# A change to a kernel

A Trainium2 kernel in raw Bass. Each change is traced through the code before it is run; then its result is given, and at the end why.

## The inputs

From the reference program:

~~~python
kernel_name = 'mk_decoder_postln_d1_seqx_r8_d5aff5'
~~~

The reference program's inputs, by name, type and shape:

~~~text
x: float32 [64, 64, 256]
ctx_2048: float32 [64, 64, 256]
mask_1xSxS2_ff0: float32 [1, 64, 64]
L0_attn_qkv: float32 [256, 768]
L0_attn_o_proj: float32 [256, 256]
L0_attn_gamma: float32 [256]
L0_attn_beta: float32 [256]
L0_xattn_Wq: float32 [256, 2048]
L0_xattn_bq: float32 [2048]
L0_xattn_Wk: float32 [256, 512]
L0_xattn_bk: float32 [512]
L0_xattn_Wv: float32 [256, 512]
L0_xattn_bv: float32 [512]
L0_xattn_Wo: float32 [2048, 256]
L0_xattn_qn_w: float32 [128]
L0_xattn_kn_w: float32 [128]
L0_ffn_gate_w: float32 [64, 256]
L0_ffn_gu_w: float32 [64, 128, 256]
L0_ffn_dp_w: float32 [64, 256, 64]
L0_ffn_sh_gate_w: float32 [64, 256]
L0_ffn_sh_up_w: float32 [64, 256]
L0_ffn_sh_down_w: float32 [256, 64]
L0_ffn_sh_gate1_w: float32 [1, 256]
~~~

## The kernel

This version passes the check below. Parts that the changes do not touch are left out, as marked.

~~~python
from collections import namedtuple
from contextlib import ExitStack
import concourse.bass as bass
from concourse import mybir
F32 = mybir.dt.float32
F32R = mybir.dt.float32r
BF16 = mybir.dt.bfloat16
I32 = mybir.dt.int32
U32 = mybir.dt.uint32
ALU = mybir.AluOpType
ACT = mybir.ActivationFunctionType
AX = mybir.AxisListType
P = 128
B, S, D = 64, 64, 256
C = D // P
# ... lines 16 to 20 left out
EXPERTS, INNER, TOP_K = 64, 64, 8
EPAIRS = EXPERTS // 2 + 1
GROUP = 3
GROUPS = EPAIRS // GROUP
# ... lines 25 to 36 left out
SHARED_STEPS = N // (2 * P)
SPARSE_STEPS = (N * TOP_K // P + EXPERTS) // 2
STEPS = SHARED_STEPS + SPARSE_STEPS
GU_W = EPAIRS * 512 + 256
DP_W = 2 * EPAIRS * D
# ... lines 42 to 50 left out
def decoder(nc, x, ctx, mask, qkv, o_proj, gamma, beta, wq, bq, wk, bk, wv, bv, wo, qn_w, kn_w, router, gate_up,
# ... lines 52 to 68 left out
    with ExitStack() as place:
        dp = place.enter_context(nc.sbuf_tensor("dp", [P, DP_W], F32))
# ... lines 71 to 75 left out
    attention_phase(nc, attention, x, ctx, mask, qkv, o_proj, gamma, beta, wq, bq, wk, bk, wv, bv, wo, qn_w, kn_w,
                    router, x1_d, slot_d, row_d, meta_d, place_d, first_d, bound_d, count, jump, gate_up, down, gu, dp,
# ... lines 78 to 82 left out
    expert_phase(nc, expert, combine, out, slot_d, row_d, meta_d, y_d, shared_d, place_d, first_d, bound_d, count, jump, w8, gu, dp,
# ... lines 84 to 109 left out
def attention_phase(nc, sig, x, ctx, mask, qkv, o_proj, gamma, beta, wq, bq, wk, bk, wv, bv, wo, qn_w, kn_w, router,
                    x1_d, slot_d, row_d, meta_d, place_d, first_d, bound_d, count, jump, gate_up, down, gu, dp,
                    places, rows, slot_of, weights, scattered, xrow):
    with ExitStack() as stack:
        def sb(name, shape, dt=F32):
            return stack.enter_context(nc.sbuf_tensor(name, shape, dt))
# ... lines 116 to 139 left out
        with nc.sbuf_tensor("wo_stage", [P, HEADS * D], F32) as wo_stage:
# ... lines 141 to 197 left out
        before = sb("before", [P, P], BF16)
# ... lines 199 to 217 left out
        def bank(name, n):
            return stack.enter_context(nc.psum_tensor(name, [P, n, 512], F32))
        bank_a, bank_b, bank_c, bank_d, bank_e = bank("bank_a", 2), bank("bank_b", 1), bank("bank_c", 2), \
            bank("bank_d", 2), bank("bank_e", 1)
# ... lines 222 to 260 left out
        def _(sp):
            def load_x(t):
                sp.wait_ge(sig["x_hat"], t)
                sp.dma_start(x_in[:, :], x[bass.ts(t, P), :]).then_inc(sig["x_loaded"], 16)
            def load_ctx(t):
                wait_alone(sp, sig["ctx_lo"], t, sig["sp_held"])
                sp.dma_start(ctx_in[:, :, :], ctx[:, :, bass.ts(t, P)]).then_inc(sig["ctx_loaded"], 16)
            def load_x_residual(t):
                sp.wait_ge(sig["h1_done"], t)
                sp.dma_start(x_res[:, :], x[bass.ts(t, P), :]).then_inc(sig["x_res_loaded"], 16)
            def load_x1_residual(t):
                wait_alone(sp, sig["x1_stored"], 16 * t + 16, sig["sp_held"])
                sp.wait_ge(sig["h2_done"], t)
                sp.dma_start(x1_res[:, :], x1_d[bass.ts(t, P), :]).then_inc(sig["x1_res_loaded"], 16)
            def store_x1(t):
                sp.wait_ge(sig["x1_normed"], t + 1)
                sp.dma_start(x1_d[bass.ts(t, P), :], x1[:, :]).then_inc(sig["x1_stored"], 16)
            def store_row(tile):
# ... lines 279 to 283 left out
                sp.dma_start(row_d[bass.ts(t, P), :], xrow[slot][:, :])\
                    .then_inc(sig[f"row_stored{slot}"], 16)
            def store_meta(t):
                wait_alone(sp, sig["slots_kept"], t + 1, sig["sp_held"])
                sp.wait_ge(sig["route_w"], t + 1)
                sp.dma_start(meta_d[bass.ts(t, P), :], meta[:, :]).then_inc(sig["meta_stored"], 16)
            def load_down():
# ... lines 291 to 295 left out
                own = dp[0:INNER, :].rearrange("p (g a h n) -> p g a h n", g=GROUPS, a=GROUP, h=2)
                for g in range(GROUPS):
                    for h in range(2):
                        sp.dma_start(own[:, g, :, h, :],
                                     down[g, h * INNER:(h + 1) * INNER, :].rearrange("p (a n) -> p a n", a=GROUP))\
                          .then_inc(weights["dp_in"], 16)
                sp.dma_start(dp[INNER:P, 8 * D:9 * D], down[GROUPS - 1, 0:INNER, 2 * D:3 * D])\
# ... lines 303 to 320 left out
            def clear(t):
# ... lines 322 to 325 left out
                elif pages_left:
                    rows = slot_d[bass.ds(FAR_ROW + (t - FAR_FROM) * (FAR_CHUNK * P), FAR_CHUNK * P), :]
# ... lines 328 to 381 left out
        def _(pool):
# ... lines 383 to 465 left out
            def scatter(tile, k):
# ... lines 467 to 472 left out
                nc.gpsimd.indirect_dma_start(
                    out=slot_d[:, :],
                    out_offset=bass.IndirectOffsetOnAxis(ap=xrow[slot][:, SLOT8 + k:SLOT8 + k + 1].bitcast(U32), axis=0),
# ... lines 476 to 497 left out
        def _(pe):
            def transpose_in(target, source):
                for c in range(C):
                    last = nc.tensor.transpose(target[:, c * P:(c + 1) * P], source[:, c * P:(c + 1) * P],
                                               identity[:, :])
                return last
            def product(target, left, right):
                for n, (a, b) in enumerate(PASSES):
                    for c in range(C):
                        last = nc.tensor.matmul(target, left[a][:, c, :], right(b, c), start=(n == 0 and c == 0),
                                                stop=(n == len(PASSES) - 1 and c == C - 1))
                return last
# ... lines 510 to 520 left out
            def self_transpose(t):
                pe.wait_ge(sig["qk_copied"], t + 1)
                pe.wait_ge(sig["v_copied"], t + 1)
                for c in range(2 * C):
                    last = nc.tensor.transpose(bank_a[:, 0, c * P:(c + 1) * P], qk[:, c * P:(c + 1) * P],
                                               identity[:, :])
                last.then_inc(sig["qk_transposed"], 1)
            def self_score(t):
                pe.wait_ge(sig["qkt_copied"], t + 1)
                for c in range(C):
                    last = nc.tensor.matmul(bank_a[:, 1, 0:P], qkt[:, c, :], qkt[:, C + c, :], start=(c == 0),
                                            stop=(c == C - 1))
                last.then_inc(sig["self_scored"], 1)
# ... lines 534 to 537 left out
            def self_attend(t):
                pe.wait_ge(sig["self_pt_copied"], t + 1)
                for c in range(C):
                    last = nc.tensor.matmul(bank_b[:, 0, c * P:(c + 1) * P], v[:, c * P:(c + 1) * P], p1t[:, :],
                                            start=True, stop=True)
                last.then_inc(sig["self_out"], 1)
            def self_output(t):
# ... lines 545 to 547 left out
                for c in range(C):
                    last = nc.tensor.matmul(bank_b[:, 0, 0:D], o1t[:, c, :], o_w[:, c, :], start=(c == 0),
                                            stop=(c == C - 1))
                last.then_inc(sig["self_proj"], 1)
# ... lines 552 to 578 left out
            def query_transpose(t, n):
# ... lines 580 to 585 left out
                for h in range(half):
                    last = nc.tensor.transpose(bank_c[:, h // 4, (h % 4) * P:(h % 4 + 1) * P], q2s[:, n * half + h, :],
                                               identity[:, :])
                last.then_inc(sig["q_transposed"], 1)
            def key_transpose(t):
# ... lines 591 to 595 left out
                for g in range(KV):
                    last = nc.tensor.transpose(bank_e[:, 0, g * P:(g + 1) * P], k2s[:, g, :], identity[:, :])
                last.then_inc(sig["k_transposed"], 1)
            def cross_score(t):
                pe.wait_ge(sig["kt_copied"], t + 1)
                pe.wait_ge(sig["qt_copied"], 2 * t + 2)
                for n in range(2):
                    for p in range(PAIRS):
                        last = nc.tensor.matmul(bank_c[:, n, p * S:(p + 1) * S],
                                                q2t[:, n, 2 * p:2 * p + 2, :].rearrange("p h s -> p (h s)"),
                                                k2t[:, p // 2, n * S:(n + 1) * S], start=True, stop=True)
                    last.then_inc(sig["scored"], 1)
            def cross_probs_transpose(t):
                pe.wait_ge(sig["cross_probs"], t + 1)
                pe.wait_ge(sig["h2_done"], t)
                for p in range(PAIRS):
                    last = nc.tensor.transpose(bank_d[:, p // 4, (p % 4) * P:(p % 4 + 1) * P],
                                               s2[:, p, :, :].rearrange("p a b -> p (a b)"), identity[:, :])
                last.then_inc(sig["cross_pt"], 1)
            def cross_attend(t, m):
# ... lines 616 to 620 left out
                for g in range(2 * m, 2 * m + 2):
                    for n in range(2):
                        last = nc.tensor.matmul(bank_d[:, n, (g % 2) * 256:(g % 2 + 1) * 256],
                                                v2[n * S:(n + 1) * S, g, :], p2t[n * S:(n + 1) * S, 2 * g:2 * g + 2, :],
                                                start=True, stop=True)
                last.then_inc(sig["cross_out"], 1)
            def cross_output(t):
# ... lines 628 to 630 left out
                for n, (a, b) in enumerate(PASSES):
                    for h in range(HEADS):
                        last = nc.tensor.matmul(bank_d[:, 0, 0:D], o2t[a][:, h, :], wo_w[b][:, h, :],
                                                start=(n == 0 and h == 0),
                                                stop=(n == len(PASSES) - 1 and h == HEADS - 1))
                last.then_inc(sig["cross_proj"], 1)
# ... lines 637 to 642 left out
            def route_score(t):
                pe.wait_ge(sig["x2t_copied"], t + 1)
                for c in range(C):
                    last = nc.tensor.matmul(bank_r[:, 0:EXPERTS + 1], x2t[:, c, :], router_w[:, c, :],
                                            start=(c == 0), stop=(c == C - 1))
                last.then_inc(sig["routed"], 1)
# ... lines 649 to 685 left out
        def _(act):
            def copy(done, target, source, start, count):
                act.wait_ge(sig[start], count)
                nc.scalar.activation(target, source, ACT.Copy).then_inc(sig[done], 1)
# ... lines 690 to 728 left out
            def copy_keys(t):
# ... lines 730 to 732 left out
                nc.scalar.activation(flat(k2t[:, :, :]), bank_e[:, 0, :], ACT.Copy, scale=key_scale[:, :])\
# ... lines 734 to 788 left out
        def _(dve):
# ... lines 790 to 1041 left out
            def table_depth():
# ... lines 1043 to 1049 left out
                nc.vector.tensor_scalar(scaled, expert, float(INNER), None, ALU.mult)\
# ... lines 1051 to 1053 left out
                nc.vector.tensor_scalar(by_pair, pair, -float(2 * INNER * GROUP - 1), None, ALU.mult)\
                    .then_inc(sig["row_found"], 1)
                nc.vector.tensor_scalar(by_group, group, float(2 * INNER * GROUP - GROUP), None, ALU.mult)\
# ... lines 1057 to 1061 left out
                nc.vector.scalar_tensor_tensor(rowi[:, :, 1], expert, float(INNER * GROUP), by_group,
                                               ALU.mult, ALU.add).then_inc(sig["depth"], 1)
            def table_rows():
# ... lines 1065 to 1069 left out
                nc.vector.scalar_tensor_tensor(place_of[:, :, 0], pair, 512.0 - 2 * INNER, scaled,
# ... lines 1071 to 1120 left out
                at(c, bias_keys)
                at(c, query_square, 1)
                at(c, query_norm)
                at(c, key_square)
                at(d, cross_out_low, 0)
            def ahead(i):
                if i == 0:
                    dve.wait_ge(sig["causal_made"], 1)
                elif i == 2:
                    dve.wait_ge(sig["small_loaded"], 16 * SMALL)
                    nc.vector.tensor_tensor(qn_c[:, :], qn_c[:, :], kn_c[:, :], ALU.mult)\
                        .then_inc(sig["key_scale_a"], 1)
                    dve.wait_ge(sig["key_scale_a"], 1)
                    nc.vector.tensor_scalar_mul(key_scale[:, :], qn_c[:, :], float(HD) ** -0.5)\
                        .then_inc(sig["key_scale"], 1)
            pipeline(dve, step, ahead=ahead, middle=mid_way)
            for make in (table_counts, table_whole, table_tiles):
                make()
            for k in range(6):
                table_scan(k)
            table_opened()
            for c in range(3):
                table_find(c)
            for make in (table_depth, table_rows, table_starts):
                make()
COMBINE_SIGNALS = """
shared_in rows_in0 rows_in1 rows_in2 rows_in3 rows_in4 weighed gathered chained stats moments var rstd normed constants4
 out_stored0 out_stored1 out_stored2 out_stored3
""".split()
EXPERT_SIGNALS = """
slots_in metas_in
identity_zeroed3 identity_made3 numbered
slots_numbered slots_open
x_in0 x_in1 x_in2 x_in3 x_in4 x_in5 x_in6 x_in7
x_turned x_copied gate_up_done silu_done gated inner_turned inner_copied y_ready y_copied
row_matched row_named row_bounded
y_stored0 y_stored1 y_stored2 y_stored3 y_scattered0 y_scattered1 y_scattered2 y_scattered3
slots_as_float w_matched w_kept w_summed
""".split()
def expert_phase(nc, sig, end, out, slot_d, row_d, meta_d, y_d, shared_d, place_d, first_d, bound_d, count, jump, w8, gu, dp,
                 places, rows, slot_of, weights, scattered, down):
    with ExitStack() as stack:
        def sb(name, shape, dt=F32):
            return stack.enter_context(nc.sbuf_tensor(name, shape, dt))
        LOADS = 5
        BY_PE = 4
        BY_DVE = TOP_K - BY_PE
        results = [sb(f"results{n}", [P, TOP_K, D]) for n in range(LOADS)]
        weighed = [sb(f"weighed{n}", [P, BY_PE, D]) for n in range(3)]
        total = [sb(f"total{n}", [P, D]) for n in range(4)]
        result = [sb(f"result{n}", [P, D]) for n in range(4)]
        sb("down_home_rest", [P, DP_W - (LOADS * TOP_K + 3 * BY_PE + 8) * D])
        shared_late = sb("shared_late", [P, TILES - 2 * KEPT, D])
        sb("gate_up_home_rest", [P, GU_W - (TILES - 2 * KEPT) * D])
        sb("tables_home", [P, 4 * TILE_ROWS + 6 * SPARSE_STEPS])
        stat = sb("stat", [P, 2, 6])
        mv = sb("mv", [P, 4, 2])
        ve = sb("ve", [P, 4])
        rs = sb("rs", [P, 4])
        minus_half = sb("minus_half4", [P, 1])
        identity = sb("identity3", [P, P])
        x_in = [sb(f"x_rows{n}", [P, 2, XW]) for n in range(8)]
        xt = [sb(f"x_turned{n}", [P, 2, C, P]) for n in range(2)]
        silu = [sb(f"silu{n}", [P, 2, INNER]) for n in range(2)]
        inter = [sb(f"inter{n}", [P, 2, INNER]) for n in range(2)]
        inter_t = [sb(f"inter_t{n}", [P, P]) for n in range(2)]
        y = [sb(f"y{n}", [P, 2, D]) for n in range(4)]
        beyond = sb("outside", [P, 2 * SPARSE_STEPS], U32)
        part = sb("part", [P, 1])
        column = sb("column", [P, TOP_K])
        match = [sb(f"match{n}", [P, 2, TOP_K]) for n in range(2)]
        matched = [sb(f"matched{n}", [P, 2]) for n in range(2)]
        named = [sb(f"named{n}", [P, 2], U32) for n in range(2)]
        target = [sb(f"target{n}", [P, 2], U32) for n in range(8)]
        slots = sb("slots", [P, TILES, TOP_K], U32)
        slots_f = slots[:, :, :].bitcast(F32)
        metas = sb("metas", [P, TILES // 2, 2 * EXPERTS])
        shared_kept = sb("shared_kept", [P, 2 * KEPT, D])
        w_match = sb("w_match", [P, TOP_K, EXPERTS])
        def bank(name, n):
# ... lines 1201 to 1207 stand in the diff
            order.append(("sparse", n))
            if n % 11 == 10 and n // 11 < later:
                order.append(("shared", SHARED_FIRST + n // 11))
        META_STEPS, META_TILES = (4, 16, 60, 88), TILES // 4
        steps_of = {step: s for s, step in enumerate(order)}
        def sparse(s):
            return order[s][0] == "sparse"
        def number(s):
            return order[s][1]
        def stays(s):
            return not sparse(s) and number(s) < KEPT
        def y_free(s):
            while s >= 0 and stays(s):
                s -= 4
            if s < 0:
                return None
            uses = sum(order[k][0] == order[s][0] and not stays(k) for k in range(s % 4, s + 1, 4))
            if sparse(s):
                return sig[f"y_scattered{s % 4}"], 32 * uses
            return sig[f"y_stored{s % 4}"], 16 * uses
        def results_loaded(t):
            return end[f"rows_in{t % LOADS}"], 16 * (t // LOADS + 1)
        def rows_loaded(s):
            return sig[f"x_in{s % 8}"], sum(48 if sparse(k) else 16 for k in range(s % 8, s + 1, 8))
        block = stack.enter_context(nc.Block())
        @block.sync
        def _(sp):
            def store_shared(s):
                k = number(s)
                sp.wait_ge(sig["y_copied"], s + 1)
                sp.dma_start(shared_d[2 * P * k:2 * P * (k + 1), :].rearrange("(j p) d -> p j d", p=P),
                             y[s % 4][:, :, :]).then_inc(sig[f"y_stored{s % 4}"], 16)
            def free_rows(s):
                if s >= 8:
                    sp.wait_ge(sig["x_turned"], s - 7)
                    if sparse(s):
                        sp.wait_ge(sig["y_ready"], s - 7)
                    if sparse(s - 8):
                        sp.wait_ge(sig["row_named"], number(s - 8) + 1)
                    else:
                        sp.wait_ge(sig["y_copied"], s - 7)
            def load_shared(s):
                k = number(s)
                free_rows(s)
                sp.dma_start(x_in[s % 8][:, :, :],
                             row_d[2 * P * k:2 * P * (k + 1), :].rearrange("(j p) d -> p j d", p=P))\
                  .then_inc(sig[f"x_in{s % 8}"], 16)
            regs = [sp.alloc_register(f"row_reg{n}") for n in range(4)]
            down_rows = down.rearrange("g p (a n) -> (g p a) n", a=GROUP)
            def load_sparse(s):
                free_rows(s)
                i = 2 * 2 * number(s)
                sp.reg_load(regs, rows[0:1, i:i + 4])
                done = sig[f"x_in{s % 8}"]
                for j in range(2):
                    at = sp.snap(regs[2 * j], min_val=1, max_val=SLOT_ROWS - P)
                    sp.dma_start(x_in[s % 8][:, j, :], slot_d[bass.ds(at, P), :]).then_inc(done, 16)
                at = sp.snap(regs[3], min_val=0, max_val=(GROUPS * P - INNER) * GROUP + GROUP - 1)
                sp.dma_start(dp[INNER:P, s % 8 * D:(s % 8 + 1) * D], down_rows[bass.ds(at, INNER, GROUP), :])\
                  .then_inc(done, 16)
            def load(s):
                if not sparse(s):
                    load_shared(s)
                    return
                if number(s) == 0:
                    sp.wait_ge(weights["tables_in"], 48)
                    for slot in range(2):
                        sp.wait_ge(scattered[slot], 16 * TOP_K * (TILES // 2))
                load_sparse(s)
            for s in range(8):
                load(s)
            for s in range(STEPS):
                if not sparse(s) and not stays(s):
                    store_shared(s)
                if s + 8 < STEPS:
                    load(s + 8)
                if s in META_STEPS:
                    t = META_STEPS.index(s) * META_TILES
                    rows_of = slice(t * P, (t + META_TILES) * P)
                    home = t % (2 * META_TILES)
                    if t >= 2 * META_TILES:
                        sp.wait_ge(sig["w_summed"], t - META_TILES)
                    sp.dma_start(metas[:, home:home + META_TILES, :], meta_d[rows_of, :].rearrange("(t p) e -> p t e", p=P))\
# ... lines 1291 to 1293 left out
            for n in range(4):
                sp.wait_ge(sig[f"y_stored{n}"], 16 * sum(not sparse(s) and not stays(s) for s in range(n, STEPS, 4)))
            sp.wait_ge(sig["gate_up_done"], STEPS)
            for t in range(2 * KEPT, TILES, SHARED_LOAD):
                sp.dma_start(shared_late[:, t - 2 * KEPT:t - 2 * KEPT + SHARED_LOAD, :],
                             shared_d[t * P:(t + SHARED_LOAD) * P, :].rearrange("(t p) d -> p t d", p=P))\
                  .then_inc(end["shared_in"], 16)
            sp.wait_ge(sig["y_ready"], STEPS)
            for n in range(4):
                sp.wait_ge(sig[f"y_scattered{n}"], 32 * sum(sparse(s) for s in range(n, STEPS, 4)))
            def load_results(t):
                if t >= LOADS:
                    sp.wait_ge(end["chained"], BY_DVE * (t - LOADS + 1))
                    sp.wait_ge(end["gathered"], t - LOADS + 1)
                sp.dma_start(results[t % LOADS][:, 0:TOP_K, :].rearrange("p k d -> p (k d)"),
                             y_d[t * P * COLS:(t + 1) * P * COLS, :].rearrange("(p k) d -> p (k d)", k=COLS))\
                  .then_inc(end[f"rows_in{t % LOADS}"], 16)
            for t in range(TILES):
                load_results(t)
        @block.gpsimd
        def _(pool):
            nc.gpsimd.memset(identity[:, :], 0.0).then_inc(sig["identity_zeroed3"], 1)
            pool.wait_ge(sig["identity_zeroed3"], 1)
            nc.gpsimd.affine_select(out=identity[:, :], in_=identity[:, :], compare_op=ALU.not_equal, fill=1.0,
                                    base=0, pattern=[[-1, P]], channel_multiplier=1).then_inc(sig["identity_made3"], 1)
            nc.gpsimd.memset(minus_half[:, :], -0.5).then_inc(end["constants4"], 1)
            def fill(out, pattern, base, step):
                nc.gpsimd.iota(out, pattern, base=base, channel_multiplier=step,
                               allow_small_or_imprecise_dtypes=True).then_inc(sig["numbered"], 1)
            fill(part[:, :], [[0, 1]], 0, 1)
            fill(column[:, :], [[1, TOP_K]], 0, 0)
            def scatter(s):
                n = number(s)
                pool.wait_ge(sig["y_copied"], s + 1)
                pool.wait_ge(sig["row_bounded"], n + 1)
                for j in range(2):
                    nc.gpsimd.indirect_dma_start(
                        out=y_d[:, :],
                        out_offset=bass.IndirectOffsetOnAxis(ap=target[n % 8][:, j:j + 1], axis=0),
                        in_=y[s % 4][:, j, :], in_offset=None, bounds_check=N * COLS - 1, oob_is_err=False)\
                        .then_inc(sig[f"y_scattered{s % 4}"], 16)
            for s in range(STEPS):
                if sparse(s):
                    scatter(s)
            for n in range(4):
                pool.wait_ge(sig[f"y_scattered{n}"], 32 * sum(sparse(s) for s in range(n, STEPS, 4)))
            def root(t):
                pool.wait_ge(end["var"], t + 1)
                nc.gpsimd.tensor_tensor(rs[:, t % 4:t % 4 + 1], ve[:, t % 4:t % 4 + 1], minus_half[:, :], ALU.pow)\
                    .then_inc(end["rstd"], 1)
            pool.wait_ge(end["constants4"], 1)
            for t in range(TILES):
                root(t)
        @block.tensor
        def _(pe):
            regs = [[pe.alloc_register(f"place_reg{n}_{m}") for m in range(3)] for n in range(3)]
            held = {}
            shared_at = (EPAIRS - 1) * 512, EXPERTS * D
            def load_places(s):
                i = 2 * 2 * number(s)
                own = regs[s % 3]
                pe.reg_load(own, places[0:1, i:i + 3])
                held[s] = (pe.snap(own[0], min_val=0, max_val=shared_at[0]),
                           pe.snap(own[1], min_val=0, max_val=shared_at[1]),
                           pe.snap(own[2], min_val=0, max_val=shared_at[0]))
            def turn_x(s):
                pe.wait_ge(*rows_loaded(s))
                if s >= 2:
                    pe.wait_ge(sig["x_copied"], s - 1)
                for j in range(2):
                    for c in range(C):
                        mm = nc.tensor.transpose(bank_x[:, s % 2, (2 * j + c) * P:(2 * j + c + 1) * P],
                                                 x_in[s % 8][:, j, c * P:(c + 1) * P], identity[:, :])
                mm.then_inc(sig["x_turned"], 1)
            def gate_and_up(s):
                if s == 0:
                    pe.wait_ge(weights["gu_in"], 16 * GROUPS)
                if sparse(s):
                    if number(s) == 0:
                        pe.wait_ge(weights["tables_in"], 48)
# ... lines 1374 to 1380 stand in the diff
                        w = gu[:, bass.ds(first + c * P, 512)].rearrange("p (w x) -> p w x", w=2)[:, :, 0:INNER]
                        mm = nc.tensor.matmul(bank_g[:, s % 2, j * P:(j + 1) * P], xt[s % 2][:, j, c, :], w,
                                              start=(c == 0), stop=(c == C - 1))
# ... lines 1384 to 1404 stand in the diff
                if s < STEPS:
                    turn_x(s)
                if 0 <= s - 1 < STEPS:
                    gate_and_up(s - 1)
                if 0 <= s - 2 < STEPS:
                    turn_inner(s - 2)
                if 0 <= s - 3 < STEPS:
                    project(s - 3)
            def gather(t):
                pe.wait_ge(*results_loaded(t))
                if t >= 4:
                    pe.wait_ge(end["chained"], BY_DVE * (t - 4) + 1)
                sums = bank_s[:, t % 4, 0:D]
                if t == 2 * KEPT:
                    pe.wait_ge(end["shared_in"], 16 * (TILES - 2 * KEPT) // SHARED_LOAD)
                shared = shared_kept[:, t, :] if t < 2 * KEPT else shared_late[:, t - 2 * KEPT, :]
                nc.tensor.matmul(sums, identity[:, :], shared, start=True, stop=False)
                for n in range(BY_PE):
                    pe.wait_ge(end["weighed"], BY_PE * t + n + 1)
                    mm = nc.tensor.matmul(sums, identity[:, :], weighed[t % 3][:, n, :], start=False,
                                          stop=(n == BY_PE - 1))
                mm.then_inc(end["gathered"], 1)
            for t in range(TILES):
                gather(t)
        @block.scalar
        def _(act):
            def copy_x(s):
                act.wait_ge(sig["x_turned"], s + 1)
                if s >= 2:
                    act.wait_ge(sig["gate_up_done"], s - 1)
                nc.scalar.activation(xt[s % 2][:, :, :, :].rearrange("p j c n -> p (j c n)"), bank_x[:, s % 2, :],
                                     ACT.Copy).then_inc(sig["x_copied"], 1)
            def gate(s):
                act.wait_ge(sig["gate_up_done"], s + 1)
                if s >= 2:
                    act.wait_ge(sig["gated"], s - 1)
                nc.scalar.activation(silu[s % 2][:, :, :],
                                     bank_g[:, s % 2, 0:2 * P].rearrange("p (j x) -> p j x", j=2)[:, :, 0:INNER],
                                     ACT.Silu).then_inc(sig["silu_done"], 1)
            def copy_inner(s):
# ... lines 1445 to 1451 stand in the diff
                    copy_x(s)
                if 0 <= s - 1 < STEPS:
                    gate(s - 1)
                if 0 <= s - 2 < STEPS:
                    copy_inner(s - 2)
            def weigh(t):
                act.wait_ge(*results_loaded(t))
                if t >= 3:
                    act.wait_ge(end["gathered"], t - 2)
                for n in range(BY_PE):
                    nc.scalar.activation(weighed[t % 3][:, n, :], results[t % LOADS][:, BY_DVE + n, :], ACT.Copy,
                                         scale=w8[:, t, BY_DVE + n:BY_DVE + n + 1]).then_inc(end["weighed"], 1)
            def store(t):
                act.wait_ge(end["normed"], t + 1)
                act.dma_start(out[bass.ts(t, P), :], result[t % 4][:, :]).then_inc(end[f"out_stored{t % 4}"], 16)
            act.wait_ge(sig["w_summed"], TILES)
            for t in range(TILES + 4):
                if t < TILES:
                    weigh(t)
                if t >= 4:
                    store(t - 4)
            for n in range(4):
                act.wait_ge(end[f"out_stored{n}"], 16 * (TILES // 4))
        @block.vector
        def _(dve):
            def table_slots():
                dve.wait_ge(sig["numbered"], 2)
                dve.wait_ge(weights["tables_in"], 48)
                nc.vector.tensor_scalar(slot_of[:, 0, :], slot_of[:, 0, :], part[:, :], None, ALU.add)\
                    .then_inc(sig["slots_numbered"], 1)
                nc.vector.tensor_scalar(slot_of[:, 1, :], slot_of[:, 1, :], part[:, :], None, ALU.is_le)\
                    .then_inc(sig["slots_open"], 1)
                nc.vector.tensor_scalar(slot_of[:, 2, :], slot_of[:, 2, :], part[:, :], None, ALU.is_gt)\
                    .then_inc(sig["slots_open"], 1)
                dve.wait_ge(sig["slots_open"], 2)
                nc.vector.tensor_tensor(slot_of[:, 1, :], slot_of[:, 1, :], slot_of[:, 2, :], ALU.max)\
                    .then_inc(sig["slots_open"], 1)
                dve.wait_ge(sig["slots_open"], 3)
                nc.vector.tensor_scalar(beyond[:, :], slot_of[:, 1, :], float(1 << 20), None, ALU.mult)\
                    .then_inc(sig["slots_open"], 1)
            def match_row(s):
                n = number(s)
                dve.wait_ge(*rows_loaded(s))
                if n == 0:
                    dve.wait_ge(sig["slots_numbered"], 1)
                if n >= 2:
                    dve.wait_ge(sig["row_named"], n - 1)
                for j in range(2):
                    nc.vector.scalar_tensor_tensor(match[n % 2][:, j, :], x_in[s % 8][:, j, SLOT8:SLOT8 + TOP_K].bitcast(U32),
                                                   slot_of[:, 0, 2 * n + j:2 * n + j + 1], column[:, :], ALU.is_equal,
                                                   ALU.mult, accum_out=matched[n % 2][:, j:j + 1])\
                        .then_inc(sig["row_matched"], 1)
            def name_row(s):
                n = number(s)
                dve.wait_ge(sig["row_matched"], 2 * n + 2)
                nc.vector.tensor_tensor(named[n % 2][:, :], matched[n % 2][:, :], x_in[s % 8][:, :, TOK], ALU.add)\
                    .then_inc(sig["row_named"], 1)
            def bound_row(s):
                n = number(s)
                dve.wait_ge(sig["row_named"], n + 1)
                if n == 0:
                    dve.wait_ge(sig["slots_open"], 4)
                if n >= 8:
                    dve.wait_ge(*y_free(steps_of["sparse", n - 8]))
                nc.vector.scalar_tensor_tensor(target[n % 8][:, :], named[n % 2][:, :], 0xFFFF,
                                               beyond[:, 2 * n:2 * n + 2], ALU.bitwise_and, ALU.bitwise_or)\
                    .then_inc(sig["row_bounded"], 1)
            def gate_inner(s):
                dve.wait_ge(sig["silu_done"], s + 1)
                if s >= 2:
                    dve.wait_ge(sig["inner_turned"], s - 1)
                nc.vector.tensor_tensor(inter[s % 2][:, :, :], silu[s % 2][:, :, :],
                                        bank_g[:, s % 2, 0:2 * P].rearrange("p (j x) -> p j x", j=2)[:, :, INNER:],
                                        ALU.mult).then_inc(sig["gated"], 1)
            def copy_y(s):
                dve.wait_ge(sig["y_ready"], s + 1)
# ... lines 1528 to 1539 stand in the diff
            def find_weights(n):
                t, stage = n // 3, n % 3
                if n % (3 * META_TILES) == 0:
                    part_of = n // (3 * META_TILES)
                    dve.wait_ge(sig["metas_in"], 16 * (part_of + 1))
                    dve.wait_ge(sig["slots_in"], 16 * (part_of + 1))
                    own = slice(t, t + META_TILES)
                    nc.vector.tensor_copy(slots_f[:, own, :], slots[:, own, :]).then_inc(sig["slots_as_float"], 1)
                    dve.wait_ge(sig["slots_as_float"], part_of + 1)
                wide = [P, TOP_K, EXPERTS]
                if stage == 0:
                    nc.vector.tensor_tensor(w_match[:, :, :], metas[:, t % (2 * META_TILES), 0:EXPERTS].unsqueeze(1).to_broadcast(wide),
                                            slots_f[:, t, :].unsqueeze(2).to_broadcast(wide), ALU.is_equal)\
                        .then_inc(sig["w_matched"], 1)
                elif stage == 1:
                    dve.wait_ge(sig["w_matched"], t + 1)
                    nc.vector.tensor_tensor(w_match[:, :, :], w_match[:, :, :],
                                            metas[:, t % (2 * META_TILES), EXPERTS:].unsqueeze(1).to_broadcast(wide), ALU.mult)\
                        .then_inc(sig["w_kept"], 1)
# ... lines 1559 to 1576 stand in the diff
                if now and 0 <= n < 3 * TILES:
                    find_weights(n)
            def chain(t, k):
                if k == 0:
                    dve.wait_ge(end["gathered"], t + 1)
                    if t >= 4:
                        dve.wait_ge(end["normed"], t - 3)
                else:
                    dve.wait_ge(end["chained"], BY_DVE * t + k)
                nc.vector.scalar_tensor_tensor(total[t % 4][:, :], results[t % LOADS][:, k, :], w8[:, t, k:k + 1],
                                               total[t % 4][:, :] if k else bank_s[:, t % 4, 0:D], ALU.mult, ALU.add)\
                    .then_inc(end["chained"], 1)
            def stats(t):
                dve.wait_ge(end["chained"], BY_DVE * (t + 1))
                nc.vector.bn_stats(stat[:, t % 2, :], total[t % 4][:, :]).then_inc(end["stats"], 1)
            def moments(t):
                dve.wait_ge(end["stats"], t + 1)
                nc.vector.bn_aggr(mv[:, t % 4, :], stat[:, t % 2, :]).then_inc(end["moments"], 1)
            def spread(t):
                dve.wait_ge(end["moments"], t + 1)
                nc.vector.tensor_scalar_add(ve[:, t % 4:t % 4 + 1], mv[:, t % 4, 1:2], LN_EPS).then_inc(end["var"], 1)
            def norm(t):
                dve.wait_ge(end["rstd"], t + 1)
                if t >= 4:
                    dve.wait_ge(end[f"out_stored{t % 4}"], 16 * (t // 4))
                nc.vector.tensor_scalar(result[t % 4][:, :], total[t % 4][:, :], mv[:, t % 4, 0:1],
                                        rs[:, t % 4:t % 4 + 1], ALU.subtract, ALU.mult).then_inc(end["normed"], 1)
            dve.wait_ge(sig["w_summed"], TILES)
            for t in range(TILES + 2):
                for k in range(BY_DVE):
                    if t < TILES:
                        chain(t, k)
                    if 0 <= t - 1 < TILES:
                        if k == 0:
                            stats(t - 1)
                        elif k == 1:
                            moments(t - 1)
                        elif k == 2:
                            spread(t - 1)
                    if k == 2 and 0 <= t - 2 < TILES:
                        norm(t - 2)
def kernel(**inputs):
    import numpy as np
    import concourse.bacc as bacc
    from concourse.bass_utils import run_bass_kernel_spmd
    def of(name):
        return np.asarray(inputs[name])
    gu = np.zeros((2 * EPAIRS, 2, INNER, D), np.float32)
    gu[:EXPERTS] = of("L0_ffn_gu_w").reshape(EXPERTS, 2, INNER, D)
    gu[EXPERTS, 0] = of("L0_ffn_sh_gate_w")
    gu[EXPERTS, 1] = of("L0_ffn_sh_up_w")
    gu = gu.reshape(GROUPS, GROUP, 2, 2, INNER, C, P).transpose(0, 6, 1, 3, 5, 2, 4)
    dp = np.zeros((2 * EPAIRS, D, INNER), np.float32)
    dp[:EXPERTS] = of("L0_ffn_dp_w")
    dp[EXPERTS] = of("L0_ffn_sh_down_w")
    dp = dp.reshape(GROUPS, GROUP, 2, D, INNER).transpose(0, 2, 4, 1, 3)
    router = np.zeros((D, EXPERTS + 1), np.float32)
    router[:, :EXPERTS] = of("L0_ffn_gate_w").T
    router[:, EXPERTS] = of("L0_ffn_sh_gate1_w")[0]
    arrays = {
        "x": of("x").reshape(N, D), "ctx": of("ctx_2048").reshape(N, C, P).transpose(2, 1, 0),
        "mask": of("mask_1xSxS2_ff0").reshape(S, S),
        "qkv": of("L0_attn_qkv"), "o_proj": of("L0_attn_o_proj"), "gamma": of("L0_attn_gamma"),
        "beta": of("L0_attn_beta"), "wq": of("L0_xattn_Wq"), "bq": of("L0_xattn_bq"), "wk": of("L0_xattn_Wk"),
        "bk": of("L0_xattn_bk"), "wv": of("L0_xattn_Wv"), "bv": of("L0_xattn_bv"), "wo": of("L0_xattn_Wo"),
        "qn_w": of("L0_xattn_qn_w"), "kn_w": of("L0_xattn_kn_w"), "router": router,
        "gate_up": gu.reshape(GROUPS, P, GROUP * 4 * P), "down": dp.reshape(GROUPS, P, GROUP * D),
    }
    arrays = {f"in_{name}": np.ascontiguousarray(a) for name, a in arrays.items()}
    nc = bacc.Bacc("TRN2", target_bir_lowering=False, num_devices=1)
    args = [nc.dram_tensor(name, a.shape, mybir.dt.from_np(a.dtype), kind="ExternalInput").ap()
            for name, a in arrays.items()]
    out = nc.dram_tensor("out", [N, D], F32, kind="ExternalOutput").ap()
    decoder(nc, *args, out)
    result = run_bass_kernel_spmd(nc, [arrays], core_ids=[0])
    return result.results[0]["out"].reshape(B, S, D)
~~~

## The check

Each version is built for the chip and then run in the instruction-level simulator with its race detector on. The run must end, and the outputs must be finite and agree with the reference within bounds. A version can fail by a data race, a semaphore race, a deadlock, NaN or inf, wrong values, a read of memory that it has not written, or a refusal by the build. The simulator fills memory that was never written with NaN and refuses most reads of bytes that still belong to an earlier tile. The race detector takes semaphore waits and drains, with what follows from them, as order. Queue order serves between TensorE's matmuls and transposes, except in the row-tile case below; on another engine it does not order a compute instruction's write after an earlier compute instruction's read, whatever the distance. It also counts as data races, when nothing orders them, two engines on one PSUM bank and 32-partition quadrant, reads included; two matmuls from different row tiles of one tiling mode into one bank and quadrant; and two Pool instructions in which different Q7 cores both read or both write the same 16 partitions, the cores being counted from each operand's start partition. A wait on an engine's compute instruction covers its earlier compute instructions. Most reads of SBUF or PSUM bytes last written under another tensor's name are refused, padding included.

## Change 1, to the kernel above

~~~diff
--- before.py
+++ after.py
@@ -1201,7 +1201,7 @@
             return stack.enter_context(nc.psum_tensor(name, [P, n, 512], F32))
         with nc.psum_tensor("bank_s", [P, 4, 512], F32) as bank_s:
             pass
-        bank_x, bank_g, bank_i, bank_y = bank("bank_x", 2), bank("bank_g", 2), bank("bank_i", 2), bank("bank_y", 2)
+        bank_x, bank_g, bank_y = bank("bank_x", 2), bank("bank_g", 2), bank("bank_y", 4)
         later = SHARED_STEPS - SHARED_FIRST
         order = [("shared", k) for k in range(SHARED_FIRST)]
         for n in range(SPARSE_STEPS):
@@ -1374,7 +1374,7 @@
                     load_places(s)
                 pe.wait_ge(sig["x_copied"], s + 1)
                 if s >= 2:
-                    pe.wait_ge(sig["gated"], s - 1)
+                    pe.wait_ge(sig["inner_copied"], s - 1)
                 for j in range(2):
                     first = held[s][2 * j] if sparse(s) else shared_at[0]
                     for c in range(C):
@@ -1384,21 +1384,19 @@
                 mm.then_inc(sig["gate_up_done"], 1)
             def turn_inner(s):
                 pe.wait_ge(sig["gated"], s + 1)
-                if s >= 2:
-                    pe.wait_ge(sig["inner_copied"], s - 1)
-                nc.tensor.transpose(bank_i[:, s % 2, 0:P], inter[s % 2][:, :, :].rearrange("p j x -> p (j x)"),
+                nc.tensor.transpose(bank_g[:, s % 2, 2 * P:3 * P], inter[s % 2][:, :, :].rearrange("p j x -> p (j x)"),
                                     identity[:, :]).then_inc(sig["inner_turned"], 1)
             def project(s):
                 if s == 0:
                     pe.wait_ge(weights["dp_in"], 16 * (2 * GROUPS + 1))
                 pe.wait_ge(sig["inner_copied"], s + 1)
-                if s >= 1:
-                    pe.wait_ge(sig["y_copied"], s)
+                if s >= 2:
+                    pe.wait_ge(sig["y_copied"], s - 1)
                 own = held[s][1] if sparse(s) else shared_at[1]
                 ring = s % 8 if sparse(s) else 8
-                nc.tensor.matmul(bank_y[:, 0, 0:D], inter_t[s % 2][0:INNER, :], dp[0:INNER, bass.ds(own, D)],
+                nc.tensor.matmul(bank_y[:, s % 2 * 2, 0:D], inter_t[s % 2][0:INNER, :], dp[0:INNER, bass.ds(own, D)],
                                  start=True, stop=True)
-                nc.tensor.matmul(bank_y[:, 1, 0:D], inter_t[s % 2][INNER:P, :], dp[INNER:P, ring * D:(ring + 1) * D],
+                nc.tensor.matmul(bank_y[:, s % 2 * 2 + 1, 0:D], inter_t[s % 2][INNER:P, :], dp[INNER:P, ring * D:(ring + 1) * D],
                                  start=True, stop=True).then_inc(sig["y_ready"], 1)
             pe.wait_ge(sig["identity_made3"], 1)
             for s in range(STEPS + 3):
@@ -1445,7 +1443,7 @@
                 act.wait_ge(sig["inner_turned"], s + 1)
                 if s >= 2:
                     act.wait_ge(sig["y_ready"], s - 1)
-                nc.scalar.activation(inter_t[s % 2][:, :], bank_i[:, s % 2, 0:P], ACT.Copy)\
+                nc.scalar.activation(inter_t[s % 2][:, :], bank_g[:, s % 2, 2 * P:3 * P], ACT.Copy)\
                     .then_inc(sig["inner_copied"], 1)
             for s in range(STEPS + 2):
                 if s < STEPS:
@@ -1528,12 +1526,12 @@
                 if s >= 4 and not stays(s) and y_free(s - 4):
                     dve.wait_ge(*y_free(s - 4))
                 if sparse(s):
-                    nc.vector.tensor_copy(y[s % 4][:, :, :], bank_y[:, :, 0:D])\
+                    nc.vector.tensor_copy(y[s % 4][:, :, :], bank_y[:, s % 2 * 2:s % 2 * 2 + 2, 0:D])\
                         .then_inc(sig["y_copied"], 1)
                     return
                 home = shared_kept[:, 2 * number(s):2 * number(s) + 2, :] if stays(s) else y[s % 4]
                 for j in range(2):
-                    last = nc.vector.scalar_tensor_tensor(home[:, j, :], bank_y[:, j, 0:D],
+                    last = nc.vector.scalar_tensor_tensor(home[:, j, :], bank_y[:, s % 2 * 2 + j, 0:D],
                                                           x_in[s % 8][:, j, GATE:GATE + 1], x_in[s % 8][:, j, 0:D],
                                                           ALU.mult, ALU.add)
                 last.then_inc(sig["y_copied"], 1)
@@ -1559,18 +1557,18 @@
                 else:
                     dve.wait_ge(sig["w_kept"], t + 1)
                     nc.vector.tensor_reduce(w8[:, t, :], w_match[:, :, :], AX.X, ALU.add).then_inc(sig["w_summed"], 1)
-            for s in range(STEPS + 3):
+            for s in range(STEPS + 4):
                 now = s < STEPS and sparse(s)
                 if now and number(s) == 0:
                     table_slots()
                 if now:
                     match_row(s)
+                if 0 <= s - 4 < STEPS:
+                    copy_y(s - 4)
                 if 0 <= s - 1 < STEPS:
                     gate_inner(s - 1)
                 if now:
                     name_row(s)
-                if 0 <= s - 3 < STEPS:
-                    copy_y(s - 3)
                 if now:
                     bound_row(s)
                 n = number(s) - 24 if now else None
~~~

### Trace

1. The hunks in order.
 - PSUM: `bank_i` goes and `bank_y` grows from 2 to 4 banks.
 - `gate_and_up(s)`: its wait changes from `gated >= s-1` to `inner_copied >= s-1`.
 - `turn_inner(s)`: it loses its `inner_copied` wait and writes `bank_g[:, s % 2, 2*P:3*P]`.
 - `project(s)`: it waits `y_copied >= s-1` from s = 2 and writes banks `s%2*2` and `s%2*2+1` of `bank_y`.
 - `copy_inner(s)`: it reads `bank_g` columns 256..383.
 - `copy_y(s)`: both forms read the pair of banks at `s%2*2`.
 - DVE loop: it runs to `STEPS + 4`, and `copy_y(s - 4)` now stands between `match_row` and `gate_inner(s - 1)`.

2. Space. `bank_s` (4 banks) is opened and closed first, so the others start at its banks. x takes 0-1, g takes 2-3 and y takes 4-7, which makes 8 banks. Columns 256..383 of a 512-column bank are in range. `bank_y` indices reach 1*2+1 = 3, and the slice reaches 2:4. This fits.

3. Does the inner transpose collide with the gate/up results that share its bank? For s = 5 the bank is g1. `gate_and_up(5)` writes columns 0..255. ACT `gate(5)` waits `gate_up_done >= 6`, and DVE `gate_inner(5)` waits `silu_done >= 6`, so the two readers are ordered. `turn_inner(5)` waits `gated >= 6`, which follows both reads. `copy_inner(5)` waits `inner_turned >= 6`. Every access to g1 within step 5 is chained.

4. Reuse of g1 at s = 7: `gate_and_up(7)` waits `inner_copied >= 6`, and the sixth increment is `copy_inner(5)`. The dropped `gated >= 6` was already waited for by PE in `turn_inner(5)`, which sits in loop trip 7, while `gate_and_up(7)` sits in trip 8. DVE `gate_inner(7)` reads g1 after `gate_up_done >= 8` by way of ACT, so it comes after `copy_inner(5)` as well. The first trips s = 0 and 1 use fresh banks. Closed by `pe.wait_ge(sig["inner_copied"], s - 1)`.

5. Accumulation bits. The Trainium skill's PSUM page says that `first_mm` clears a whole bank on the written quadrants, bits only. Could the transpose land inside an open group in g1? Both c passes of each j in `gate_and_up(s)` are issued back to back, and j = 0 is closed before j = 1 starts. `turn_inner(s-1)` comes after the whole function. No group is open when the bits change, and data already written stays. The transposed data has no accumulation to lose.

6. `turn_inner(s)` without its own wait: its target was last read by `copy_inner(s-2)`. PE waited for that in `gate_and_up(s)`, one trip earlier. `inter[s % 2]` is protected by `inner_turned >= s-1` in `gate_inner(s)`. `inter_t[s % 2]` is overwritten by `copy_inner(s)` only after `y_ready >= s-1`, which is `project(s-2)`. Closed.

7. `bank_y`. `project(5)` writes banks 2 and 3 of y, and `project(7)` is next there. Its wait is `y_copied >= 6`, the increment of `copy_y(5)`. For a shared step that increment is on the second of two DVE instructions, and a wait covers the earlier one. While `copy_y(5)` reads banks 2 and 3, `project(6)` may write banks 0 and 1: different banks. s = 0 and 1 need no wait. The row tiles at partitions 0 and 64 keep separate banks (even index for the low tile, odd for the high one), so within this phase no bank of `bank_y` meets two row tiles of this mode.

8. Did anything else rest on `project(s)` waiting for `y_copied >= s`? The `dp` ring: `load_sparse(s)` waits `y_ready >= s-7`, i.e. `project(s-8)`, unchanged. `x_in` of a shared step: SP waits `y_copied >= s-7`. `y[s % 4]`: `copy_y` still waits `y_free(s-4)`. Registers `regs[s % 3]`: `load_places(s+3)` is in trip s+4, after `project(s)` in trip s+3. `shared_kept`, read by `gather`: `project(STEPS-1)` waits `y_copied >= STEPS-2`. Kept steps are the shared ones with numbers below `KEPT`, and the last of them is step 61. STEPS = 16 + 160 = 176, so the wait is 174, far past them.

9. DVE order. `bound_row(s)` waits on `y_free` of sparse n-8, at step s-8 or s-9. Could a newer scatter on the same semaphore meet that wait? For step s-8 the next user of the slot is step s-4. `scatter(s-4)` needs `copy_y(s-4)`, which first waits `y_free(s-8)`. That copy is in trip s, ahead of `bound_row(s)`, so DVE has already seen the value. For s-9, `copy_y(s-5)` ran in trip s-1 and waited the same count, unless step s-5 is kept; then the next user of the slot is step s-1, whose copy comes after `bound_row(s)`. Had the copy stood after `bound_row`, the wait would simply be first; either way it is ordered.

10. Other DVE reuses. `named[n % 2]` is written after `row_matched >= 2n+2`, whose increments come from instructions later than `bound_row(n-2)`. `matched` is guarded by `row_named >= n-1`. `w_match` stage 0 follows waits on `row_matched` and `row_named` of the same trip, which cover the earlier reduce. `find_weights` and its condition stay at the trip's end.

11. Deadlock, middle trip 100. PE trip 100: `turn_x(100)`, `gate_and_up(99)` needing `copy_inner(97)`, `turn_inner(98)`, `project(97)` needing `copy_inner(97)` and `copy_y(95)`. `copy_inner(97)` is in ACT trip 99. Before it come `copy_x(99)` (PE trip 99) and `gate(98)` (PE trip 99, `gate_and_up(98)`), and it needs `turn_inner(97)`, PE trip 99, and `project(95)`, PE trip 98. All of these are issued earlier.
 `copy_y(95)` is in DVE trip 99, after `match_row(99)` and `gate_inner(97)` of trip 98. Row 99 is loaded in SP trip 91, which needs at most `y_ready`, `row_named` or `y_copied` of step 91. `copy_y(91)` is in DVE trip 95. `gate_inner(97)` needs `turn_inner(95)` and `gate(97)`, with `gate_and_up(97)` in PE trip 98. Nothing points forward.

12. `copy_y(96)` in DVE trip 100 needs `project(96)`, PE trip 99. PE trip 99 needs `turn_inner(97)`, hence `gate_inner(97)` in DVE trip 98, already past. `gate_inner(99)`, now behind `copy_y(96)`, is first needed in PE trip 101. No cycle. `y_free(92)` inside `copy_y(96)` needs a scatter or store of step 92, which depends on `copy_y(92)` in DVE trip 96 and `bound_row(92)` in trip 92. The SP wait on `w_summed` at step 60 wants 8: stage 2 at number 24+23 = 47. `SHARED_FIRST` is left out, but the DVE trip concerned now asks only for an older copy than before, so this wait gains no new dependence.

13. Last trips. DVE trip 179 does `copy_y(175)`; 176 copies match `y_copied` up to `s + 1` = 176. PE trip 178 does `project(175)`, waiting `y_copied >= 174`, from DVE trip 177. Closed.

14. Combine phase. `gather` writes `bank_s` over x and g. The new last reader of g is `copy_inner(175)`, and `project(175)` waited `inner_copied >= 176`. DVE's last g read is covered by `gated >= 176`. `copy_y(174)` and `copy_y(175)` read y banks, which `bank_s` does not touch. `results` over `dp` waits `y_ready >= STEPS`. The chain reads `bank_s` only after PE wrote it, under that name.

15. Forecast: no fault was found. The riskiest new access is the transpose into the bank that holds the gate/up product and its reuse two steps later. It is closed by `gated >= s+1` before the transpose and `inner_copied >= s-1` before the next product. The second risk, the doubled `bank_y`, is closed by `y_copied >= s-1` with matching indices in all four places. The version should pass.

Verdict before the run: it passes the check (chance of passing: 93 in 100).

### Result

The version passed the check.

## Why change 1 passed

A near version failed with a data race:

~~~text
PsumBankConflict: PSUM bank conflict (core 0): PE WRITE(bank_y) and the earlier PE WRITE(bank_y) both use PSUM bank 6, partitions 0-31, and nothing orders them: the earlier instruction is PE instruction #5439 and engine PE is only synchronized with PE instructions through #5429. PSUM collision: two Tensor Engine matmuls from different row tiles (stationary operands at SBUF partitions 0 and 64, tiling mode 64x128) write the same PSUM bank quadrant (partitions 0-127 and 0-127) without ordering. The PE array runs different row tiles of one tiling mode concurrently; on trn2 this is NRT error 1004 (PSUM_COLLISION) at 4 or more fp32 columns per matmul and silently wrong sums at 1-2 columns.
[cut]
~~~

From that version to this one:

~~~diff
--- before.py
+++ after.py
@@ -1202,5 +1202,5 @@
         with nc.psum_tensor("bank_s", [P, 4, 512], F32) as bank_s:
             pass
-        bank_x, bank_g, bank_i, bank_y = bank("bank_x", 2), bank("bank_g", 2), bank("bank_i", 2), bank("bank_y", 2)
+        bank_x, bank_g, bank_y = bank("bank_x", 2), bank("bank_g", 2), bank("bank_y", 4)
         later = SHARED_STEPS - SHARED_FIRST
         order = [("shared", k) for k in range(SHARED_FIRST)]
@@ -1375,5 +1375,5 @@
                 pe.wait_ge(sig["x_copied"], s + 1)
                 if s >= 2:
-                    pe.wait_ge(sig["gated"], s - 1)
+                    pe.wait_ge(sig["inner_copied"], s - 1)
                 for j in range(2):
                     first = held[s][2 * j] if sparse(s) else shared_at[0]
@@ -1385,7 +1385,5 @@
             def turn_inner(s):
                 pe.wait_ge(sig["gated"], s + 1)
-                if s >= 2:
-                    pe.wait_ge(sig["inner_copied"], s - 1)
-                nc.tensor.transpose(bank_i[:, s % 2, 0:P], inter[s % 2][:, :, :].rearrange("p j x -> p (j x)"),
+                nc.tensor.transpose(bank_g[:, s % 2, 2 * P:3 * P], inter[s % 2][:, :, :].rearrange("p j x -> p (j x)"),
                                     identity[:, :]).then_inc(sig["inner_turned"], 1)
             def project(s):
@@ -1397,7 +1395,7 @@
                 own = held[s][1] if sparse(s) else shared_at[1]
                 ring = s % 8 if sparse(s) else 8
-                nc.tensor.matmul(bank_y[:, s % 2, 0:D], inter_t[s % 2][0:INNER, :], dp[0:INNER, bass.ds(own, D)],
+                nc.tensor.matmul(bank_y[:, s % 2 * 2, 0:D], inter_t[s % 2][0:INNER, :], dp[0:INNER, bass.ds(own, D)],
                                  start=True, stop=True)
-                nc.tensor.matmul(bank_y[:, s % 2, D:2 * D], inter_t[s % 2][INNER:P, :], dp[INNER:P, ring * D:(ring + 1) * D],
+                nc.tensor.matmul(bank_y[:, s % 2 * 2 + 1, 0:D], inter_t[s % 2][INNER:P, :], dp[INNER:P, ring * D:(ring + 1) * D],
                                  start=True, stop=True).then_inc(sig["y_ready"], 1)
             pe.wait_ge(sig["identity_made3"], 1)
@@ -1446,5 +1444,5 @@
                 if s >= 2:
                     act.wait_ge(sig["y_ready"], s - 1)
-                nc.scalar.activation(inter_t[s % 2][:, :], bank_i[:, s % 2, 0:P], ACT.Copy)\
+                nc.scalar.activation(inter_t[s % 2][:, :], bank_g[:, s % 2, 2 * P:3 * P], ACT.Copy)\
                     .then_inc(sig["inner_copied"], 1)
             for s in range(STEPS + 2):
@@ -1529,10 +1527,10 @@
                     dve.wait_ge(*y_free(s - 4))
                 if sparse(s):
-                    nc.vector.tensor_copy(y[s % 4][:, :, :].rearrange("p j d -> p (j d)"), bank_y[:, s % 2, :])\
+                    nc.vector.tensor_copy(y[s % 4][:, :, :], bank_y[:, s % 2 * 2:s % 2 * 2 + 2, 0:D])\
                         .then_inc(sig["y_copied"], 1)
                     return
                 home = shared_kept[:, 2 * number(s):2 * number(s) + 2, :] if stays(s) else y[s % 4]
                 for j in range(2):
-                    last = nc.vector.scalar_tensor_tensor(home[:, j, :], bank_y[:, s % 2, j * D:(j + 1) * D],
+                    last = nc.vector.scalar_tensor_tensor(home[:, j, :], bank_y[:, s % 2 * 2 + j, 0:D],
                                                           x_in[s % 8][:, j, GATE:GATE + 1], x_in[s % 8][:, j, 0:D],
                                                           ALU.mult, ALU.add)
~~~

The place most likely to break is `project`. Its two matmuls take their stationary operand from `inter_t[s % 2][0:INNER, :]` and `inter_t[s % 2][INNER:P, :]`, so they run in row tiles at partitions 0 and 64, and nothing waits between them. They write `bank_y[:, s % 2 * 2, 0:D]` and `bank_y[:, s % 2 * 2 + 1, 0:D]`, which are different banks at every step.

The near version wrote both into `bank_y[:, s % 2, ...]`, columns `0:D` and `D:2 * D`. Its message names bank 6 and stationary operands at partitions 0 and 64. Bank 6 is that version's first `bank_y` bank, after two banks each for x, g and i. Disjoint columns did not help. The rule, from the message and the Trainium skill's PSUM page, is that different row tiles of one tiling mode may not write one bank and quadrant unordered.

Two banks per step, double-buffered, need four, so `bank_i` had to go. The inner transpose now shares `bank_g`. `pe.wait_ge(sig["gated"], s + 1)` puts it after both gate/up readers, and `pe.wait_ge(sig["inner_copied"], s - 1)` holds the next product in that bank until the transpose is copied. Reuse of a `bank_y` pair is held by `pe.wait_ge(sig["y_copied"], s - 1)`.

On a chip. No chip run of this version is shown, and a pass in the simulator leaves that open.

The trace in hindsight. The forecast was right. Step 7 decided it: it saw that the tiles at partitions 0 and 64 keep separate banks, even index for the low one and odd for the high one, which is what the near version lost. Steps 3 to 6 closed the sharing of `bank_g`. Recounted: x, g and y fill 2 + 2 + 4 = 8 banks; 16 + 160 = 176 steps; `project(175)` waits for 174 copies, and DVE trip 179 makes copy 176. Step 12 argued around the left-out `SHARED_FIRST`, and step 8 took N as 4096 from B and S because its own line is left out. The pass settles, for the simulator, the moved `copy_y` and the absence of a cycle.

To carry over. When PSUM outputs are regrouped to double-buffer them, check that two unordered matmuls of one tiling mode whose stationary operands start at different row-tile partitions still write different banks or quadrants, since disjoint columns of one bank and quadrant are not enough. When another buffer gives up its banks for this, follow its new home through write, last read and reuse.
